# A change to a kernel

A Trainium2 kernel in raw Bass. Each change is traced through the code before it is run; then its result is given, and at the end why.

## The inputs

The reference program's inputs, by name, type and shape:

~~~text
x: float32 [12500, 64]
src: int32 [212500]
dst: int32 [212500]
edge_attr_64: float32 [212500, 64]
L0_gnn_W: float32 [64, 128]
L0_gnn_attn_l: float32 [2, 64]
L0_gnn_attn_r: float32 [2, 64]
L0_gnn_bn_gamma: float32 [64]
L0_gnn_bn_beta: float32 [64]
L1_gnn_W1: float32 [64, 64]
L1_gnn_a1s: float32 [64]
L1_gnn_a1d: float32 [64]
L1_gnn_b1: float32 [64]
L1_gnn_W2: float32 [64, 64]
L1_gnn_a2s: float32 [64]
L1_gnn_a2d: float32 [64]
L1_gnn_b2: float32 [64]
L1_gnn_W3: float32 [64, 64]
L1_gnn_a3s: float32 [64]
L1_gnn_a3d: float32 [64]
L1_gnn_b3: float32 [64]
~~~

## The kernel

This version passes the check below. Parts that the changes do not touch are left out, as marked.

~~~python
from contextlib import ExitStack
import concourse.bass as bass
from concourse import mybir
F32 = mybir.dt.float32
I32 = mybir.dt.int32
BF16 = mybir.dt.bfloat16
ALU = mybir.AluOpType
ACT = mybir.ActivationFunctionType
AX = mybir.AxisListType
P = 128
D = 64
ROWS = 125
NB = P
CUTS = 5
Q = 16
CAP = P * Q
GROUP = 4
BANK = 512
CHUNKS = -(-Q // GROUP)
RING = 4
SLOPE = 0.2
EPS = 1e-5
BIG = float(2 ** 80)
ROW = D + 3
INTS = 4
FLOATS = 2
def bcast(ap, axis, count):
    wide = ap.unsqueeze(axis)
    shape = list(wide.shape)
    shape[axis] = count
    return wide.to_broadcast(shape)
def chunk_cols(g):
    return range(g * GROUP, min((g + 1) * GROUP, Q))
class Constants:
    def __init__(self, nc, ctx):
        def sb(name, shape, dt=F32):
            return ctx.enter_context(nc.sbuf_tensor(name, shape, dt))
        self.ident = sb("ident", [P, P])
        self.ones = sb("ones", [P, P])
        self.iota_nodes = sb("iota_nodes", [P, NB])
        self.lag = sb("lag", [P, P])
# ... lines 42 to 47 stand in the diff
    def sem(self, name):
        self.taken.append(self.nc.alloc_semaphore(name=name))
        return self.taken[-1]
# ... lines 51 to 54 left out
def wait_apart(eng, sem, value, passed):
    eng.wait_ge(sem, value)
    eng.sem_inc(passed, 1)
def own_steps(eng, chain, base=0):
    count = {}
    def step(ins, signal=None):
        signal, before = (chain, base) if signal is None else (signal, 0)
        count[id(signal)] = count.get(id(signal), 0) + 1
        ins.then_inc(signal, 1)
        eng.wait_ge(signal, before + count[id(signal)])
    step.taken = lambda: count[id(chain)]
    return step
def list_units(nc, con, dst, unit_ints, unit_floats, n_nodes, n_edges, make_nodes):
# ... lines 68 to 72 left out
    SUMS = 5
    assert rows * row_len == n_edges and dst.shape[0] >= groups * CAP
    assert SUMS * (per_part + 1) <= BANK and blocks <= groups <= P and groups < 256
    with ExitStack() as ctx:
        def sb(name, shape, dt=F32):
            return ctx.enter_context(nc.sbuf_tensor(name, shape, dt))
# ... lines 79 to 117 left out
        sem = con.sem
        dst_loaded, stored = sem("dst_loaded"), sem("list_stored")
# ... lines 120 to 125 left out
        with nc.Block() as block:
# ... lines 127 to 260 left out
            def _(te):
# ... lines 262 to 269 left out
                for c in range(per_part + 1):
                    ins = te.matmul(ps_sums[:, SUMS * c:SUMS * (c + 1)],
# ... lines 272 to 279 left out
        self.ve, self.n, self.step = ve, nodes, own_steps(ve, nodes.chain)
# ... lines 281 to 284 left out
        ve, n = self.ve, self.n
# ... lines 286 to 292 left out
        ve, n = self.ve, self.n
# ... lines 294 to 297 left out
        ve, n = self.ve, self.n
# ... lines 299 to 303 left out
class FirstNodes:
    def __init__(self, nc, con, ctx, x, x_nodes, attn_l, attn_r, w, table, heads):
        def sb(name, shape, dt=F32):
            return ctx.enter_context(nc.sbuf_tensor(name, shape, dt))
        def ps(name):
            return ctx.enter_context(nc.psum_tensor(name, [P, BANK], F32))
        sem = con.sem
        self.con, self.x, self.attn, self.w, self.table, self.heads = con, x, (attn_l, attn_r), w, table, heads
# ... lines 312 to 318 left out
        self.small = [sb(f"n0_small{k}", [ROWS, nb])[:, :] for k in range(3)]
# ... lines 320 to 329 left out
        self.turned, self.turned_copied, self.multiplied, self.products_copied, self.stored = (
            sem("n0_turned"), sem("n0_turned_copied"), sem("n0_multiplied"), sem("n0_products_copied"),
            sem("n0_stored"))
# ... lines 333 to 357 left out
        step = own_steps(ve, self.w_made)
# ... lines 359 to 407 left out
    def tensor(self, te, first, last):
        if first == 0:
            te.wait_ge(self.w_made, 5)
        for g in range(first, last):
            if g < self.groups:
# ... lines 413 to 416 left out
                for j in range(GROUP // 2):
                    b = g * GROUP + 2 * j
                    ins = te.transpose(self.ps_t[g % 2][:, j * ROWS:(j + 1) * ROWS],
# ... lines 420 to 422 left out
            if g >= 1:
# ... lines 424 to 426 left out
                for j in range(GROUP // 2):
                    at = 2 * j * self.width
                    ins = te.matmul(self.ps_o[(g - 1) % 2][0:ROWS, at:at + 2 * self.width],
# ... lines 430 to 443 left out
class MiddleNodes:
    def __init__(self, nc, con, ctx, x, gamma, beta, w, a_src, a_dst):
        def sb(name, shape, dt=F32):
            return ctx.enter_context(nc.sbuf_tensor(name, shape, dt))
        self.nc, self.con, self.x = nc, con, x
# ... lines 449 to 468 left out
    def run(self, h_rows, x_rows, table):
        nc, con, nb, chunks, groups = self.nc, self.con, self.nb, self.chunks, self.groups
# ... lines 471 to 482 left out
        with ExitStack() as ctx:
            def sb(name, shape, dt=F32):
                return ctx.enter_context(nc.sbuf_tensor(name, shape, dt))
# ... lines 486 to 505 left out
            turned, turned_copied, multiplied, products_scaled, stored = (
                sem("n1_turned"), sem("n1_turned_copied"), sem("n1_multiplied"), sem("n1_products_scaled"),
                sem("n1_stored"))
            with nc.Block() as block:
# ... lines 510 to 579 left out
                def _(ac):
# ... lines 581 to 593 left out
                    def scale_products(g):
# ... lines 595 to 597 left out
                        for j in range(GROUP):
                            b = g * GROUP + j
                            ins = ac.activation(rows_out[:, b, 1:ROW], ps_o[g % 2][0:ROWS, j * width:(j + 1) * width],
# ... lines 601 to 621 left out
                def _(te):
# ... lines 623 to 625 left out
                    for c in range(chunks):
                        te.wait_ge(h_loaded[c], 16)
                        for cols in wide(self.cols(c).start, self.cols(c).stop):
                            ins = sum_blocks(ps_mean, hs, cols, cols.start == 0, cols.stop == nb)
                    ins.then_inc(summed, 1)
                    for c in range(chunks):
                        te.wait_ge(squared, c + 1)
                        for cols in wide(self.cols(c).start, self.cols(c).stop):
                            ins = sum_blocks(ps_var, sq, cols, cols.start == 0, cols.stop == nb)
                    ins.then_inc(var_summed, 1)
                    te.wait_ge(w_made, 7)
                    for g in range(groups + 1):
                        if g < groups:
# ... lines 639 to 642 left out
                            for j in range(GROUP // 2):
                                b = g * GROUP + 2 * j
                                ins = te.transpose(ps_t[g % 2][:, j * ROWS:(j + 1) * ROWS],
                                                   hs[:, b:b + 2, :].rearrange("p t d -> p (t d)"),
                                                   con.ident[0:ROWS, 0:ROWS])
                            ins.then_inc(turned, 1)
                        if g >= 1:
# ... lines 650 to 652 left out
                            for j in range(GROUP // 2):
                                at = 2 * j * width
                                ins = te.matmul(ps_o[(g - 1) % 2][0:ROWS, at:at + 2 * width],
                                                h_t[(g - 1) % 2][:, j * ROWS:(j + 1) * ROWS], pair_w[:, :])
                            ins.then_inc(multiplied, 1)
def heads_layer(nc, con, name, units, src, dst, table, out, middle, edge_attr, attn_l, w_out):
# ... lines 659 to 663 left out
    PARTS = 3
    PAIRS = Q // 2
    TURN_BANKS = 2
    IN_PSUM = GROUP
    HALVED = (Q - IN_PSUM) // 3
    IOTA_AT = P
    assert HALVED == IN_PSUM
    RESULT_AT, PROJ_AT, CARRY_AT = heads * part, heads * part + NB, heads * part + NB + D
    MAX_AT = BANK // 2
    MAX_IN_AT = Q * PARTS * vals
    assert CARRY_AT + heads * part <= BANK and MAX_IN_AT + heads <= MAX_AT
    with ExitStack() as ctx:
        def sb(tag, shape, dt=F32):
            return ctx.enter_context(nc.sbuf_tensor(f"{name}_{tag}", shape, dt))
        def ps(tag):
            return ctx.enter_context(nc.psum_tensor(f"{name}_{tag}", [P, BANK], F32))
        def sem(tag):
            return con.sem(f"{name}_{tag}")
# ... lines 682 to 685 left out
        def before(h, by=1):
# ... lines 687 to 690 left out
        idx = ring(sb, "idx", [P, Q], I32)
        dst_ids = ring(sb, "dst_ids", [P, Q], I32)
        rows_in = ring(sb, "rows_in", [P, Q, row])
# ... lines 694 to 699 left out
        mask = sb("mask", [P, Q, NB], BF16)
# ... lines 701 to 735 left out
        int_loaded, idx_loaded, meta_loaded, own_loaded, gathered, stored, edges_loaded = (
            ring(sem, tag) for tag in ("int_loaded", "idx_loaded", "meta_loaded", "own_loaded",
                                      "gathered", "stored", "edges_loaded"))
# ... lines 739 to 744 stand in the diff
        local_made, onehot_built, turned, onehot_copied, mask_made, unit_used = (
            sem("local_made"), sem("onehot_built"), sem("turned"), sem("onehot_copied"), sem("mask_made"),
            sem("unit_used"))
        pairs_turned, pairs_copied, scored, scores_copied, scores_ready = (
            sem("pairs_turned"), sem("pairs_copied"), sem("scored"), sem("scores_copied"), sem("scores_ready"))
        masked_made, columns_maxed, maxima_turned = (
            sem("masked_made"), sem("columns_maxed"), sem("maxima_turned"))
        split_made, expanded, logits_made, weights_made, rescaled = (
            sem("split_made"), sem("expanded"), sem("logits_made"), sem("weights_made"), sem("rescaled"))
# ... lines 754 to 756 left out
        def last_round(eng):
            last = eng.value_load(con.last_unit[0:1, 0:1], min_val=0, max_val=unit_ints.shape[0] - 2 * RING)
            return eng.snap(last // RING)
        def unit_rounds(eng):
            return eng.snap(last_round(eng) + 1)
        with nc.Block() as block:
            @block.sync
            def _(sp):
                def node0_of(ints):
                    return sp.value_load(ints[0:1, 0:1], min_val=0, max_val=table.shape[0] - NB)
                def load_window(tile, array, edge0, loaded):
                    window = array[bass.ds(edge0, CAP)]
                    if len(array.shape) == 1:
                        sp.dma_start(tile[:, :], window.rearrange("(p t) -> p t", p=P)).then_inc(loaded, 16)
                    else:
                        sp.dma_start(tile[:, :, :], window.rearrange("(p t) d -> p t d", p=P)).then_inc(loaded, 16)
                def wait_used(sem, value, wait):
                    if wait:
                        wait_apart(sp, sem, value, passed_sp)
                def load_unit(u, h, k, wait):
                    wait_used(gathered[h], 16 * Q * k, wait)
                    load_int(u, h)
                    wait_apart(sp, int_loaded[h], 16 * k + 16, passed_sp)
                    node0 = node0_of(unit_int[h])
                    edge0 = sp.value_load(unit_int[h][0:1, 1:2], min_val=0, max_val=src.shape[0] - CAP)
                    load_edges(u, h, k, wait, node0, edge0)
                def load_int(u, h):
                    sp.dma_start(unit_int[h][:, :], unit_ints[bass.ds(u, 1), :]).then_inc(int_loaded[h], 16)
                def load_edges(u, h, k, wait, node0, edge0):
                    load_window(idx[h], src, edge0, idx_loaded[h])
                    wait_used(local_made, RING * k + h + 1 - RING, wait)
                    load_window(dst_ids[h], dst, edge0, meta_loaded[h])
                    sp.dma_start(unit_par[h][:, :], unit_floats[bass.ds(u, 1), :].to_broadcast([P, FLOATS])
                                 ).then_inc(meta_loaded[h], 16)
                    wait_used(unit_used, RING * k + h + 1 - RING, wait)
                    sp.dma_start(own[h][:, :], table[bass.ds(node0, NB), :]).then_inc(own_loaded[h], 16)
                    wait_used(rows_weighted, RING * k + h + 2 - RING, wait or h == RING - 1)
# ... lines 794 to 797 left out
                def store(u, h, k):
# ... lines 799 to 801 left out
                    wait_apart(sp, stored[before(h)], 16 * k + 32 + 16 * (h > 0), passed_sp)
                    wait_apart(sp, out_made, u + 4, passed_sp)
                    sp.dma_start(out[bass.ds(node0, NB), :], out_sb[h][:, :]).then_inc(stored[h], 16)
                for h in range(RING):
                    sp.sem_inc(stored[h], 32)
# ... lines 807 to 810 left out
                rounds = sp.snap(last + 1)
# ... lines 812 to 814 left out
                                 ).then_inc(w_loaded, 16)
                sp.dma_start(al[:, :], attn_l.rearrange("h d -> (h d)").partition_broadcast(P)
                             ).then_inc(w_loaded, 16)
# ... lines 818 to 823 stand in the diff
                        store(h - 2, h - 2, 0)
                with sp.Fori(0, last) as i:
                    for h in range(RING):
                        n = sp.snap(RING * i + RING + h)
                        load_unit(n + RING, h, i + 2, True)
                        store(sp.snap(RING * i + RING - 2 + h), before(h, 2), sp.snap(i + 1) if h >= 2 else i)
# ... lines 830 to 835 stand in the diff
                    wait_apart(sp, own_loaded[h], 16 * rounds + 16, passed_sp)
                    if h == 0:
                        wait_apart(sp, store_int_loaded[0], 32 * rounds + 16, passed_sp)
                    wait_apart(sp, edges_loaded[h], 16 * rounds + 16, passed_sp)
                    wait_apart(sp, stored[h], 16 * rounds + 32, passed_sp)
            @block.gpsimd
            def _(gp):
                rounds = unit_rounds(gp)
                def gather(h, t):
                    gp.indirect_dma_start(rows_in[h][:, t, :], None, table[:, :],
                                          bass.IndirectOffsetOnAxis(ap=idx[h][:, t:t + 1], axis=0)
                                          ).then_inc(gathered[h], 16)
                with gp.Fori(0, rounds) as i:
                    for h in range(RING):
                        gp.wait_ge(rows_taken[h], i + 1)
                        wait_apart(gp, idx_loaded[h], 16 * i + 16, passed_gp)
# ... lines 852 to 854 left out
            def _(ve):
                rounds = unit_rounds(ve)
                STEPS = 24
                for h in range(RING):
                    ve.sem_inc(rows_taken[h], 1)
# ... lines 860 to 870 left out
                def localize(k, h):
                    ve.wait_ge(meta_loaded[h], 32 * k + 32)
# ... lines 873 to 875 left out
                    ve.tensor_scalar(dst_local[:, :], dst_ids[h][:, :], unit_par[h][:, 0:1], None,
                                     ALU.subtract).then_inc(local_made, 1)
# ... lines 878 to 881 left out
                def take_rows(i, h, n):
                    ve.wait_ge(gathered[h], 16 * Q * i + 16 * Q)
# ... lines 884 to 889 left out
                def begin(i, h, step):
                    ve.wait_ge(own_loaded[h], 16 * i + 16)
                    step(ve.tensor_copy(node_vals[:, 0:heads], own[h][:, D + heads:row]))
                    ve.sem_inc(unit_used, 1)
                def head_max(n, hd, step):
# ... lines 895 to 902 left out
                    ve.sem_inc(columns_maxed, 1)
                def finish(n, step):
# ... lines 905 to 910 left out
                    ve.tensor_scalar(result[:, D:2 * D], acc[:, part:part + D], inverse[:, 1:2], None,
                                     ALU.mult).then_inc(result_made, 1)
# ... lines 913 to 981 left out
            def _(ac):
# ... lines 983 to 989 left out
                def copy_pairs(n):
                    ac.wait_ge(pairs_turned, n + 1)
                    for j0 in range(0, PAIRS, GROUP):
                        j1 = min(j0 + GROUP, PAIRS)
                        ins = ac.activation(
# ... lines 995 to 1027 left out
                def make_masked(n, hd):
                    for t in range(Q):
                        tile = ps_masked[hd][:, t, :] if t < IN_PSUM else masked[:, hd, t - IN_PSUM, :]
                        ins = ac.activation(tile, mask[:, t, :], ACT.Identity, bias=scores_sum[:, t, hd:hd + 1])
# ... lines 1032 to 1037 left out
                with ac.Fori(0, rounds) as i:
                    for h in range(RING):
# ... lines 1040 to 1054 left out
                        ac.activation(weights, logits[:, :, :], ACT.Exp).then_inc(weights_made, 1)
                        ac.activation(rescale[h][:, :], rescale[h][:, :], ACT.Exp).then_inc(rescaled, 1)
# ... lines 1057 to 1063 left out
            def _(te):
                rounds = unit_rounds(te)
                def turn_pairs(n, k, h):
# ... lines 1067 to 1069 left out
                    for j in range(PAIRS):
                        ins = te.transpose(ps_turn[j // GROUP][:, j % GROUP * P:(j % GROUP + 1) * P],
                                           edges[h][:, 2 * j:2 * j + 2, :].rearrange("p t d -> p (t d)"),
                                           con.ident[:, :])
                    ins.then_inc(pairs_turned, 1)
                def score_pairs(n):
# ... lines 1076 to 1078 left out
                    for j in range(PAIRS):
                        at = 2 * heads * j
                        ins = te.matmul(ps_scores[:, at:at + 2 * heads], pairs_t[:, j, :], pair_w[:, :])
                    ins.then_inc(scored, 1)
                def turn_onehot(n, h, chunks):
                    te.wait_ge(onehot_built, n + 1)
                    te.wait_ge(pairs_copied, n + 1)
                    for g in chunks:
                        if g >= TURN_BANKS:
                            te.wait_ge(onehot_copied, CHUNKS * n + g - TURN_BANKS + 1)
                        for t in chunk_cols(g):
                            ins = te.transpose(ps_turn[g % TURN_BANKS][0:NB, t % GROUP * P:(t % GROUP + 1) * P],
                                               onehot[h][:, t, :], con.ident[:, :])
                        ins.then_inc(turned, 1)
                def turn_result(n, h):
                    te.wait_ge(out_made, n + 1)
                    wait_apart(te, result_made, n + 1, passed_te)
                    te.matmul(carry_ps, shift_mat[before(h)][:, :], acc[:, :])
                    te.transpose(result_ps, result[:, :], con.ident[0:NB, 0:NB]).then_inc(result_turned, 1)
                def project(n):
                    te.wait_ge(result_copied, n + 1)
                    te.matmul(proj_ps, result_t[:, :], w_heads[:, :]).then_inc(projected, 1)
                def aggregate(n, h):
                    te.wait_ge(out_made, n + 2)
                    te.wait_ge(rows_weighted, n + 1)
                    for t in range(Q):
                        ins = te.matmul(acc_ps, onehot[h][:, t, :], weighted[:, t, :], start=t == 0, stop=t == Q - 1)
                    ins.then_inc(aggregated, 1)
                te.sem_inc(aggregated, 2)
# ... lines 1108 to 1113 left out
                with te.Fori(0, rounds) as i:
                    for h in range(RING):
# ... lines 1116 to 1120 left out
                        for hd in range(heads):
                            ins = te.transpose(ps_edge[0:NB, MAX_AT + hd * P:MAX_AT + (hd + 1) * P],
                                               column_max[:, hd, :], con.ident[:, :])
                        ins.then_inc(maxima_turned, 1)
                        turn_result(n, h)
                        te.wait_ge(split_made, n + 1)
                        for t in range(Q):
                            te.matmul(ps_edge[:, PARTS * vals * t:PARTS * vals * (t + 1)],
# ... lines 1129 to 1132 left out
                        project(n)
                        turn_pairs(n + 2, i + (h >= 2), before(h, 2))
                        aggregate(n, before(h))
                n = te.snap(RING * rounds)
                turn_result(n, 0)
                project(n)
                aggregate(n, RING - 1)
                turn_result(te.snap(n + 1), 1)
                project(te.snap(n + 1))
def plain_layer(nc, con, name, units, src, dst, table, out, bias, residual=None, last_rows=None, next_weights=None):
    unit_ints, unit_floats = units
    part = D + 1
    src_at, dst_at = part, part + 1
# ... lines 1146 to 1151 stand in the diff
    IOTA_AT, MROW_AT, MAX_AT, MAX_IN_AT = 0, P, 2 * P, 3 * P
    PROJ_AT, CARRY_AT = P, P
    with ExitStack() as ctx:
        def sb(tag, shape, dt=F32):
            return ctx.enter_context(nc.sbuf_tensor(f"{name}_{tag}", shape, dt))
        def ps(tag, banks=1):
            return ctx.enter_context(nc.psum_tensor(f"{name}_{tag}", [P, banks * BANK], F32))
        def sem(tag):
            return con.sem(f"{name}_{tag}")
# ... lines 1161 to 1166 left out
        def before(h, by=1):
            return (h - by) % RING
        unit_int = ring(sb, "unit_int", [1, INTS], I32)
        store_int = [sb(f"store_int{k}", [1, INTS], I32) for k in range(2)]
        unit_par = ring(sb, "unit_par", [P, FLOATS])
        idx = ring(sb, "idx", [P, Q], I32)
        dst_ids = ring(sb, "dst_ids", [P, Q], I32)
        rows_all = sb("rows_in", [P, RING, Q, ROW])
        rows_in = [rows_all[:, k, :, :] for k in range(RING)]
# ... lines 1176 to 1179 left out
        mask = two(sb, "mask", [P, Q, NB])
        score_sb = sb("score_sb", [P, THIRD, NB])
        small = sb("small", [P, Q - THIRD, NB])
        prob = two(sb, "prob", [P, Q, NB])
# ... lines 1184 to 1202 left out
        ps_score = ps("ps_score", -(-(Q - THIRD) * NB // BANK))
        ps_max, ps_er, ps_sums, ps_out = ps("ps_max"), ps("ps_er"), two(ps, "ps_sums"), ps("ps_out")
        score_ps = ps_score[:, 0:(Q - THIRD) * NB].rearrange("p (t n) -> p t n", n=NB)
        iota, max_row = (ps_max[:, at:at + NB] for at in (IOTA_AT, MROW_AT))
        maxima = ps_max[0:NB, MAX_AT:MAX_AT + P]
        er_row = ps_er[:, 0:NB]
        carried_max = ps_max[0:NB, MAX_IN_AT:MAX_IN_AT + 1]
# ... lines 1210 to 1230 stand in the diff
            last = eng.value_load(con.last_unit[0:1, 0:1], min_val=0, max_val=unit_ints.shape[0] - 2 * RING)
            return eng.snap(last // RING)
        def unit_rounds(eng):
            return eng.snap(last_round(eng) + 1)
        with nc.Block() as block:
            @block.sync
            def _(sp):
                def node0_of(ints):
                    return sp.value_load(ints[0:1, 0:1], min_val=0, max_val=table.shape[0] - NB)
                def load_window(tile, array, edge0, loaded):
                    sp.dma_start(tile[:, :], array[bass.ds(edge0, CAP)].rearrange("(p t) -> p t", p=P)
                                 ).then_inc(loaded, 16)
                def wait_used(sem, value, wait):
# ... lines 1244 to 1250 stand in the diff
                    edge0 = sp.value_load(unit_int[h][0:1, 1:2], min_val=0, max_val=src.shape[0] - CAP)
                    load_edges(u, h, k, wait, node0, edge0)
# ... lines 1253 to 1259 stand in the diff
                    sp.dma_start(unit_par[h][:, :], unit_floats[bass.ds(u, 1), :].to_broadcast([P, FLOATS])
                                 ).then_inc(meta_loaded[h], 16)
                    sp.dma_start(own[h][:, :], table[bass.ds(node0, NB), :]).then_inc(own_loaded[h], 16)
                def load_residual(n, h):
                    if residual is not None:
                        node0 = node0_of(unit_int[h])
                        if not isinstance(n, int) or n >= 2:
                            wait_apart(sp, out_made, n, passed_sp)
                        sp.dma_start(res_sb[h][:, :], residual[bass.ds(node0, NB), :]
                                     ).then_inc(res_loaded[h], 16)
# ... lines 1270 to 1272 left out
                def store(u, h, k):
# ... lines 1274 to 1280 left out
                        last0 = sp.value_load(store_int[h % 2][0:1, 3:4], min_val=0, max_val=2 * NB)
                    wait_apart(sp, stored[before(h)], k16 * k + 2 * k16 + k16 * (h > 0), passed_sp)
                    wait_apart(sp, out_made, u + OFF, passed_sp)
# ... lines 1284 to 1289 stand in the diff
                last = last_round(sp)
                rounds = sp.snap(last + 1)
                sp.dma_start(bias_sb[:, :], bias.partition_broadcast(NB)).then_inc(w_loaded, 16)
                if next_weights:
                    load_extended(sp, ext, *next_weights, w_loaded)
                for h in range(RING):
                    sp.sem_inc(stored[h], 32 * STORES)
                for h in range(RING - 2, RING):
                    sp.sem_inc(res_loaded[h], 16)
                for h in range(1, RING):
                    load_unit(h, h, 0, False)
                sp.wait_ge(int_loaded[0], 16)
# ... lines 1302 to 1306 left out
                with sp.Fori(0, last) as i:
                    for h in range(RING):
# ... lines 1309 to 1311 left out
                        store(sp.snap(RING * i + RING - 2 + h), before(h, 2), sp.snap(i + 1) if h >= 2 else i)
                for h in range(2, RING):
                    store(sp.snap(RING * last + h), h, last)
                for h in range(RING):
                    wait_apart(sp, idx_loaded[h], 16 * rounds + 16, passed_sp)
                    wait_apart(sp, meta_loaded[h], 32 * rounds + 32, passed_sp)
                    wait_apart(sp, own_loaded[h], 16 * rounds + 16, passed_sp)
                    if h == 0:
                        wait_apart(sp, store_int_loaded[0], 32 * rounds + 16, passed_sp)
                    wait_apart(sp, stored[h], 16 * STORES * rounds + 32 * STORES, passed_sp)
                if residual is not None:
                    sp.dma_start(out[N_OUT - NB:N_OUT, :], last_rows[NB:2 * NB, :]).then_inc(last_stored, 16)
                    sp.wait_ge(last_stored, 16)
            @block.gpsimd
            def _(gp):
                rounds = unit_rounds(gp)
# ... lines 1328 to 1336 stand in the diff
                        gp.wait_ge(aggregated, n + OFF - RING + 1)
                        wait_apart(gp, idx_loaded[h], 16 * i + 16, passed_gp)
                        for t in range(Q):
                            gather(h, t)
            @block.vector
# ... lines 1342 to 1347 stand in the diff
                step = own_steps(ve, state_set)
                step(ve.memset(acc_in[:, :], 0.0))
# ... lines 1350 to 1354 left out
                step(ve.memset(prob[1][:, :, :], 0.0))
                step(ve.memset(sums[0], 0.0))
                step(ve.tensor_copy(iota, con.iota_nodes[:, :]))
                if residual is not None:
                    step(ve.memset(res_sb[RING - 2][:, :], 0.0))
                    step(ve.memset(res_sb[RING - 1][:, :], 0.0))
                    ve.sem_inc(out_made, 1)
# ... lines 1362 to 1364 left out
                def localize(k, h):
                    ve.wait_ge(meta_loaded[h], 32 * k + 32)
                    ve.tensor_scalar(dst_local[:, :], dst_ids[h][:, :], unit_par[h][:, 0:1], None,
                                     ALU.subtract).then_inc(local_made, 1)
# ... lines 1369 to 1375 left out
                def finish(i, h, n, step):
# ... lines 1377 to 1385 left out
                    ve.scalar_tensor_tensor(result[:, :], acc[:, 1:part], inverse[:, 0:1], bias_sb[:, :],
                                            ALU.mult, ALU.add).then_inc(result_made, 1)
                    if residual is not None:
                        ve.wait_ge(result_made, n + 1)
                        ve.wait_ge(res_loaded[k], 16 * i + 16)
                        ve.wait_ge(stored[k], 16 * STORES * (i + 1 + (h >= 2)))
                        ve.tensor_tensor(out_sb[k][:, :], result[:, :], res_sb[k][:, :], ALU.add
                                         ).then_inc(out_made, 1)
                def begin_sums(h, n, step):
                    row = self_row[(h - 1) % 2]
                    ve.wait_ge(acc_turned, n + 1)
                    step(ve.tensor_tensor(acc_in[:, :], row[:, :], carried[h % 2], ALU.add))
                def make_shift(k, h):
                    ve.wait_ge(meta_loaded[h], 32 * k + 32)
                    ve.tensor_scalar(shift_mat[h % 2][:, :], con.lag[:, :], unit_par[h][0:NB, 1:2], None, ALU.is_equal)
                def begin(i, h, step):
# ... lines 1402 to 1404 left out
                    ve.wait_ge(own_loaded[h], 16 * i + 16)
                    step(ve.tensor_tensor(self_max[:, :], own[h][:, src_at:src_at + 1], own[h][:, dst_at:dst_at + 1],
                                          ALU.add))
                    step(ve.scalar_tensor_tensor(self_max[:, :], self_max[:, :], SLOPE, self_max[:, :],
                                                 ALU.mult, ALU.max))
                    step(ve.scalar_tensor_tensor(max_before[:, :], self_max[:, :], fresh[:, 0:1], carried_max,
                                                 ALU.mult, ALU.add))
# ... lines 1412 to 1432 stand in the diff
                    step(ve.scalar_tensor_tensor(max_unit[:, :], max_unit[:, :], SLOPE, max_unit[:, :],
# ... lines 1434 to 1445 stand in the diff
                with ve.Fori(0, rounds) as i:
                    for h in range(RING):
                        n = ve.snap(RING * i + h)
                        step = own_steps(ve, chain, ve.snap(n * STEPS))
# ... lines 1450 to 1455 left out
                n = ve.snap(RING * rounds)
                step = own_steps(ve, chain, ve.snap(n * STEPS))
                finish(rounds, 0, n, step)
                begin_sums(0, n, step)
                finish(rounds, 1, ve.snap(n + 1), step)
            @block.scalar
            def _(ac):
                rounds = unit_rounds(ac)
                def widen_er(n, k, h):
                    ac.wait_ge(own_loaded[h], 16 * k + 16)
                    if not isinstance(n, int):
# ... lines 1467 to 1473 left out
                def copy_out(i, h, n):
                    if residual is None:
                        k = before(h, 2)
                        ac.wait_ge(projected, n + 1)
# ... lines 1478 to 1507 stand in the diff
                    n = ac.snap(RING * rounds + h)
                    copy_result(n)
                    copy_out(rounds, h, n)
            @block.tensor
            def _(te):
                rounds = unit_rounds(te)
                def turn_er(n):
                    te.wait_ge(er_made, n + 1)
                    if not isinstance(n, int):
                        te.wait_ge(mask_made, n)
                    te.transpose(er_row, er_wide[:, :], con.ident[0:NB, 0:NB]).then_inc(er_turned, 1)
                def project(n):
                    if residual is None:
                        te.wait_ge(result_copied, n + 1)
                        te.matmul(ps_proj, result_t[:, :], ext[0][:, :]
                                  ).then_inc(projected, 1)
                def turn_result(n):
                    if residual is None:
                        te.wait_ge(out_made, n + 1)
                        wait_apart(te, result_made, n + 1, passed_te)
                        te.transpose(ps_result, result[:, :], con.ident[0:NB, 0:NB]).then_inc(result_turned, 1)
# ... lines 1529 to 1539 stand in the diff
                te.wait_ge(rows_set, 1)
                te.wait_ge(state_set, 13 if next_weights else 11)
                if next_weights:
                    te.wait_ge(w_made, 4)
                turn_er(0)
                with te.Fori(0, te.snap(RING // 2 * rounds)) as i:
                    for h in range(2):
# ... lines 1547 to 1571 stand in the diff
    groups = -(-n_edges // CAP)
    grid = -(-(blocks * groups + 2 * RING) // P) * P
    rows = n_nodes + NB
    def dram(name, shape, dt=F32):
        return nc.dram_tensor(name, shape, dt).ap()
    unit_ints, unit_floats = dram("unit_ints", (grid, INTS), I32), dram("unit_floats", (grid, FLOATS))
# ... lines 1578 to 1581 left out
    with ExitStack() as ctx:
        con = Constants(nc, ctx)
        con.pads = [t[n_nodes:rows, :] for t in [h_in, x_mid] + tables]
# ... lines 1585 to 1592 left out
        for k, (bias, following) in enumerate(plain):
            con.end_phase()
            plain_layer(nc, con, f"plain{k}", units, src, dst, tables[k], tables[k + 1] if following else out,
                        bias, residual=None if following else x_mid, last_rows=last_rows,
# ... lines 1597 to 1616 left out
~~~

## The check

Each version is built for the chip and then run in the instruction-level simulator with its race detector on. The run must end, and the outputs must be finite and agree with the reference within bounds. A version can fail by a data race, a semaphore race, a deadlock, NaN or inf, wrong values, a read of memory that it has not written, or a refusal by the build. The simulator fills memory that was never written with NaN and refuses most reads of bytes that still belong to an earlier tile. The race detector takes semaphore waits and drains, with what follows from them, as order. Queue order serves between TensorE's matmuls and transposes, except in the row-tile case below; on another engine it does not order a compute instruction's write after an earlier compute instruction's read, whatever the distance. It also counts as data races, when nothing orders them, two engines on one PSUM bank and 32-partition quadrant, reads included; two matmuls from different row tiles of one tiling mode into one bank and quadrant; and two Pool instructions in which different Q7 cores both read or both write the same 16 partitions, the cores being counted from each operand's start partition. A wait on an engine's compute instruction covers its earlier compute instructions. Most reads of SBUF or PSUM bytes last written under another tensor's name are refused, padding included.

## Change 1, to the kernel above

~~~diff
--- before.py
+++ after.py
@@ -42,6 +42,7 @@
         self.node_id = sb("node_id", [P, 1])
         self.eps = sb("eps", [P, 1])
         self.last_unit = sb("last_unit", [1, 1], I32)
+        self.first_idx = sb("first_idx", [P, Q], I32)
         self.nc = nc
         self.taken = []
         self.pads = []
@@ -739,6 +740,7 @@
         rows_taken = ring(sem, "rows_taken")
         store_int_loaded = [sem(f"store_int_loaded{k}") for k in range(2)]
         w_loaded, w_made, state_set = sem("w_loaded"), sem("w_made"), sem("state_set")
+        first_loaded = sem("first_loaded")
         middle_loaded = sem("middle_loaded")
         chain = sem("chain")
         passed_sp, passed_gp, passed_te = sem("passed_sp"), sem("passed_gp"), sem("passed_te")
@@ -818,6 +820,7 @@
                 for h in range(1, RING):
                     load_unit(h, h, 0, False)
                 middle_count = middle.load(sp, middle_loaded)
+                load_window(con.first_idx, src, 0, first_loaded)
                 for h in range(RING):
                     load_unit(RING + h, h, 1, True)
                     if h >= 2:
@@ -830,6 +833,7 @@
                 for h in range(2, RING):
                     store(sp.snap(RING * last + h), h, last)
                 sp.wait_ge(middle_loaded, middle_count)
+                sp.wait_ge(first_loaded, 16)
                 for h in range(RING):
                     wait_apart(sp, idx_loaded[h], 16 * rounds + 16, passed_sp)
                     wait_apart(sp, meta_loaded[h], 32 * rounds + 32, passed_sp)
@@ -1146,6 +1150,8 @@
     out_cols = D if residual is not None else ROW
     OFF = RING
     HALF, REST = Q // 2, 12
+    EARLY = REST
+    PARTS = slice(0, GROUP), slice(GROUP, HALF), slice(HALF, Q)
     THIRD = Q // 4
     STORES = 2 if residual is not None else 1
     N_OUT = out.shape[0]
@@ -1210,21 +1216,22 @@
         sums = [t[0:NB, 0:part] for t in ps_sums]
         carried = [t[0:NB, CARRY_AT:CARRY_AT + part] for t in ps_sums]
         ps_result, ps_proj = ps_out[0:D, 0:NB], ps_out[0:NB, PROJ_AT:PROJ_AT + ROW - 1]
-        int_loaded, idx_loaded, meta_loaded, own_loaded, gathered, stored, res_loaded = (
+        int_loaded, idx_loaded, meta_loaded, own_loaded, gathered, gathered_last, stored, res_loaded = (
             ring(sem, tag) for tag in ("int_loaded", "idx_loaded", "meta_loaded", "own_loaded",
-                                      "gathered", "stored", "res_loaded"))
+                                      "gathered", "gathered_last", "stored", "res_loaded"))
         store_int_loaded = [sem(f"store_int_loaded{k}") for k in range(2)]
         w_loaded, w_made, state_set = sem("w_loaded"), sem("w_made"), sem("state_set")
         chain = sem("chain")
         passed_sp, passed_gp, passed_te = sem("passed_sp"), sem("passed_gp"), sem("passed_te")
         local_made, mask_made, unit_used = sem("local_made"), sem("mask_made"), sem("unit_used")
         er_made, er_turned = sem("er_made"), sem("er_turned")
-        scored, tops_made, shrunk, scores_taken = sem("scored"), sem("tops_made"), sem("shrunk"), sem("scores_taken")
+        scored_early, scored, tops_made, shrunk, scores_taken = (
+            sem("scored_early"), sem("scored"), sem("tops_made"), sem("shrunk"), sem("scores_taken"))
         columns_maxed, maxima_turned = sem("columns_maxed"), sem("maxima_turned")
         max_made, max_turned = sem("max_made"), sem("max_turned")
         logits_made, weights_made, rescaled = sem("logits_made"), sem("weights_made"), sem("rescaled")
         aggregated, acc_turned, acc_carried = sem("aggregated"), sem("acc_turned"), sem("acc_carried")
-        last_stored, rows_set = sem("last_stored"), sem("rows_set")
+        last_stored, rows_set, first_copied = sem("last_stored"), sem("rows_set"), sem("first_copied")
         result_made, result_turned, result_copied, projected, out_made = (
             sem("result_made"), sem("result_turned"), sem("result_copied"), sem("projected"), sem("out_made"))
         def last_round(eng):
@@ -1244,7 +1251,8 @@
                     if wait:
                         wait_apart(sp, sem, value, passed_sp)
                 def load_unit(u, h, k, wait):
-                    wait_used(gathered[h], 16 * Q * k, wait)
+                    wait_used(gathered[h], 16 * EARLY * k, wait)
+                    wait_used(gathered_last[h], 16 * (Q - EARLY) * k, wait)
                     load_int(u, h)
                     wait_apart(sp, int_loaded[h], 16 * k + 16, passed_sp)
                     node0 = node0_of(unit_int[h])
@@ -1253,7 +1261,8 @@
                 def load_int(u, h):
                     sp.dma_start(unit_int[h][:, :], unit_ints[bass.ds(u, 1), :]).then_inc(int_loaded[h], 16)
                 def load_edges(u, h, k, wait, node0, edge0):
-                    load_window(idx[h], src, edge0, idx_loaded[h])
+                    if not isinstance(u, int) or u > 0:
+                        load_window(idx[h], src, edge0, idx_loaded[h])
                     wait_used(local_made, RING * k + h + 1 - RING, wait)
                     load_window(dst_ids[h], dst, edge0, meta_loaded[h])
                     wait_used(unit_used, RING * k + h + 1 - RING, wait)
@@ -1284,6 +1293,7 @@
                     sp.dma_start(out[bass.ds(node0, NB), :], out_sb[h][:, :]).then_inc(stored[h], 16)
                     if residual is not None:
                         sp.dma_start(last_rows[bass.ds(last0, NB), :], out_sb[h][:, :]).then_inc(stored[h], 16)
+                sp.sem_inc(idx_loaded[0], 16)
                 load_edges(0, 0, 0, False, 0, 0)
                 load_int(0, 0)
                 load_store_int(0, 0)
@@ -1328,9 +1338,8 @@
                 def gather(h, t):
                     gp.indirect_dma_start(rows_in[h][:, t, :], None, table[:, :],
                                           bass.IndirectOffsetOnAxis(ap=idx[h][:, t:t + 1], axis=0)
-                                          ).then_inc(gathered[h], 16)
-                gp.memset(rows_in[RING - 1][:, :, :], 0.0).then_inc(rows_set, 1)
-                gp.wait_ge(rows_set, 1)
+                                          ).then_inc(gathered[h] if t < EARLY else gathered_last[h], 16)
+                gp.wait_ge(first_copied, 1)
                 with gp.Fori(0, rounds) as i:
                     for h in range(RING):
                         n = gp.snap(RING * i + h)
@@ -1342,6 +1351,8 @@
             def _(ve):
                 rounds = unit_rounds(ve)
                 STEPS = 17
+                ve.tensor_copy(idx[0][:, :], con.first_idx[:, :]).then_inc(first_copied, 1)
+                ve.memset(rows_in[RING - 1][:, :, :], 0.0).then_inc(rows_set, 1)
                 ve.wait_ge(w_loaded, 4 * 16 if next_weights else 16)
                 if next_weights:
                     make_extended(ve, own_steps(ve, w_made), ext)
@@ -1412,21 +1423,19 @@
                     step(ve.tensor_scalar(row[:, :], own[h][:, 0:part], fresh[:, 0:1], None, ALU.mult))
                     ve.sem_inc(unit_used, 1)
                 def weigh(i, n, h, step):
-                    ve.wait_ge(scored, n + 1)
+                    tile = prob[h % 2]
+                    ve.wait_ge(scored_early, n + 1)
                     step(ve.tensor_tensor(top[:, :, :], score_sb[:, :, :], score_ps[:, 0:THIRD, :], ALU.max))
                     step(ve.tensor_tensor(top[:, :, :], top[:, :, :], score_ps[:, THIRD:2 * THIRD, :], ALU.max))
+                    step(ve.scalar_tensor_tensor(tile[:, 0:THIRD, :], score_sb[:, :, :], SLOPE, score_sb[:, :, :],
+                                                 ALU.mult, ALU.max))
+                    ve.wait_ge(scored, n + 1)
                     ve.tensor_tensor(top[:, :, :], top[:, :, :], score_ps[:, 2 * THIRD:3 * THIRD, :], ALU.max
                                      ).then_inc(tops_made, 1)
                     ve.wait_ge(tops_made, n + 1)
                     step(ve.tensor_tensor(top[:, 0:2, :], top[:, 0:2, :], top[:, 2:4, :], ALU.max))
                     ve.tensor_tensor(column_max[:, :], top[:, 0, :], top[:, 1, :], ALU.max
                                      ).then_inc(columns_maxed, 1)
-                    tile = prob[h % 2]
-                    step(ve.scalar_tensor_tensor(tile[:, 0:THIRD, :], score_sb[:, :, :], SLOPE, score_sb[:, :, :],
-                                                 ALU.mult, ALU.max))
-                    ve.wait_ge(shrunk, n + 1)
-                    ve.tensor_tensor(tile[:, THIRD:Q, :], small[:, :, :], score_ps, ALU.max).then_inc(scores_taken, 1)
-                    begin_sums(h, n, step)
                     make_shift(i + (h == RING - 1), after(h))
                     ve.wait_ge(maxima_turned, n + 1)
                     step(ve.tensor_reduce(max_unit[:, :], maxima, AX.X, ALU.max))
@@ -1434,12 +1443,17 @@
                                                  ALU.mult, ALU.max))
                     ve.tensor_tensor(max_wide[:, :], max_before[:, :].to_broadcast([NB, P]),
                                      max_unit[:, :].to_broadcast([NB, P]), ALU.max).then_inc(max_made, 1)
+                    begin_sums(h, n, step)
+                    ve.wait_ge(shrunk, n + 1)
+                    ve.tensor_tensor(tile[:, THIRD:Q, :], small[:, :, :], score_ps, ALU.max).then_inc(scores_taken, 1)
                     ve.wait_ge(max_made, n + 1)
                     step(ve.tensor_tensor(rescale[h][:, :], max_before[:, :], max_wide[:, 0:1], ALU.subtract))
                     ve.wait_ge(max_turned, n + 1)
                     ve.wait_ge(scores_taken, n + 2)
-                    ve.tensor_tensor(tile[:, :, :], tile[:, :, :], bcast(max_row, 1, Q), ALU.subtract
-                                     ).then_inc(logits_made, 1)
+                    for cols in PARTS:
+                        count = cols.stop - cols.start
+                        ve.tensor_tensor(tile[:, cols, :], tile[:, cols, :], bcast(max_row, 1, count), ALU.subtract
+                                         ).then_inc(logits_made, 1)
                 localize(0, 0)
                 make_shift(0, 0)
                 build_mask(0, 0, step)
@@ -1478,30 +1492,36 @@
                         ac.wait_ge(stored[k], 16 * i + 16 + 16 * (h >= 2))
                         ac.activation(out_sb[k][:, 1:ROW], ps_proj, ACT.Copy
                                       ).then_inc(out_made, 1)
+                def score(h, tiles):
+                    for t in tiles:
+                        ins = ac.activation(score_sb[:, t, :] if t < THIRD else score_ps[:, t - THIRD, :],
+                                            mask[h % 2][:, t, :], ACT.Identity,
+                                            bias=rows_in[h][:, t, src_at:src_at + 1])
+                    return ins
                 if residual is None:
                     ac.sem_inc(out_made, 1)
                     ac.wait_ge(state_set, 13)
                 ac.sem_inc(rescaled, 2)
-                ac.sem_inc(weights_made, 1)
+                ac.sem_inc(weights_made, len(PARTS))
                 ac.sem_inc(scores_taken, 1)
                 widen_er(0, 0, 0)
                 with ac.Fori(0, rounds) as i:
                     for h in range(RING):
                         n = ac.snap(RING * i + h)
                         widen_er(n + 1, i + (h == RING - 1), after(h))
-                        ac.wait_ge(gathered[h], 16 * Q * i + 16 * Q)
                         ac.wait_ge(mask_made, n + 1)
                         ac.wait_ge(scores_taken, n + 1)
-                        for t in range(Q):
-                            ins = ac.activation(score_sb[:, t, :] if t < THIRD else score_ps[:, t - THIRD, :],
-                                                mask[h % 2][:, t, :], ACT.Identity,
-                                                bias=rows_in[h][:, t, src_at:src_at + 1])
-                        ins.then_inc(scored, 1)
+                        ac.wait_ge(gathered[h], 16 * EARLY * i + 16 * EARLY)
+                        score(h, range(0, EARLY)).then_inc(scored_early, 1)
+                        ac.wait_ge(gathered_last[h], 16 * (Q - EARLY) * i + 16 * (Q - EARLY))
+                        score(h, range(EARLY, Q)).then_inc(scored, 1)
                         ac.wait_ge(tops_made, n + 1)
                         ac.activation(small[:, :, :], score_ps, ACT.Copy, scale=SLOPE).then_inc(shrunk, 1)
                         copy_result(n)
-                        ac.wait_ge(logits_made, n + 1)
-                        ac.activation(prob[h % 2][:, :, :], prob[h % 2][:, :, :], ACT.Exp).then_inc(weights_made, 1)
+                        for k, cols in enumerate(PARTS):
+                            ac.wait_ge(logits_made, len(PARTS) * n + k + 1)
+                            ac.activation(prob[h % 2][:, cols, :], prob[h % 2][:, cols, :], ACT.Exp
+                                          ).then_inc(weights_made, 1)
                         ac.activation(rescale[h][:, :], rescale[h][:, :], ACT.Exp).then_inc(rescaled, 1)
                         copy_out(i, h, n)
                 for h in range(2):
@@ -1529,11 +1549,14 @@
                 def turn_sums(n, h):
                     wait_apart(te, result_made, n + 1, passed_te)
                     te.matmul(carried[h % 2], shift_mat[(h - 1) % 2][:, :], acc[:, :]).then_inc(acc_turned, 1)
-                def aggregate(slot, h, cols):
-                    for t in cols:
+                def aggregate(n, slot, h, tiles):
+                    for t in tiles:
+                        for k, cols in enumerate(PARTS):
+                            if t == cols.start:
+                                te.wait_ge(weights_made, len(PARTS) * n + k + 1)
                         rows = rows_all[:, bass.ds(slot, 1), t, 0:part].rearrange("p s d -> p (s d)")
                         ins = te.matmul(sums[h % 2], prob[h % 2][:, t, :], rows, start=t == 0, stop=t == Q - 1)
-                    if Q - 1 in cols:
+                    if Q - 1 in tiles:
                         ins.then_inc(aggregated, 1)
                 te.sem_inc(aggregated, OFF - 1)
                 te.sem_inc(result_turned, 1)
@@ -1547,25 +1570,25 @@
                         n = te.snap(2 * i + h)
                         slot = te.snap((n + RING - 1) % RING)
                         turn_er(n + 1)
-                        te.wait_ge(weights_made, n + 1)
-                        aggregate(slot, h - 1, range(0, HALF))
+                        aggregate(n, slot, h - 1, range(0, HALF))
                         turn_sums(n, h)
                         turn_result(n)
                         te.wait_ge(columns_maxed, n + 1)
                         te.transpose(maxima, column_max[:, :], con.ident[:, :]).then_inc(maxima_turned, 1)
-                        aggregate(slot, h - 1, range(HALF, REST))
+                        aggregate(n, slot, h - 1, range(HALF, REST))
                         te.wait_ge(max_made, n + 1)
                         te.matmul(carried_max, shift_mat[(h + 1) % 2][:, :], max_wide[:, 0:1])
                         te.transpose(max_row, max_wide[:, :], con.ident[0:NB, 0:NB]).then_inc(max_turned, 1)
                         project(n)
-                        aggregate(slot, h - 1, range(REST, Q))
+                        aggregate(n, slot, h - 1, range(REST, Q))
                 n = te.snap(RING * rounds)
                 turn_sums(n, 0)
-                te.wait_ge(weights_made, n + 1)
-                aggregate(RING - 1, 1, range(Q))
-                for k in range(2):
-                    turn_result(te.snap(n + k))
-                    project(te.snap(n + k))
+                turn_result(n)
+                aggregate(n, RING - 1, 1, range(0, HALF))
+                project(n)
+                aggregate(n, RING - 1, 1, range(HALF, Q))
+                turn_result(te.snap(n + 1))
+                project(te.snap(n + 1))
 def graph_network(nc, n_nodes, n_edges, x, src, dst, edge_attr, w0, attn_l, attn_r, gamma, beta, w1, a1s,
                   a1d, b1, w2, a2s, a2d, b2, w3, a3s, a3d, b3, out):
     blocks = -(-n_nodes // NB)
~~~

### Trace

**Step 1. The hunks.**
- Constants: new SBUF `first_idx` [P, Q] I32, 64 bytes per partition.
- Heads layer: semaphore `first_loaded`; SP loads `con.first_idx` from `src` at 0 and waits for 16 near its end.
- Plain constants: `EARLY` = 12, `PARTS` = 0:4, 4:8, 8:16.
- Semaphores: `gathered_last` ring, `scored_early`, `first_copied`.
- SP: `load_unit` waits on both gather counts; unit 0 skips the `idx` load; `sem_inc(idx_loaded[0], 16)`.
- Pool: the gather increment is split; the memset of `rows_in[3]` moves to Vector; Pool waits on `first_copied`.
- Vector start: the copy into `idx[0]` and the memset.
- `weigh`: early maxima, early write of `tile[:, 0:4]`, `begin_sums` and the `scores_taken` write moved later, subtraction in three parts.
- Scalar: scoring in two runs, exp in three parts, `weights_made` seeded with 3.
- Tensor: `aggregate` waits per part; the tail is reordered.

**Step 2. `first_idx`.** SP waits `first_loaded` 16 inside the heads block, so the data has landed before the plain layers. Its window is `src[0:2048]` as "(p t)", the same window that `load_edges(0, 0, 0, False, 0, 0)` took. The Vector copy has int32 on both sides, which suits node ids of this kind. Pool gathers only after `first_copied` 1 and `idx_loaded[0]` 16. The next DMA into `idx[0]` (unit 4) waits `gathered[0]` 192 and `gathered_last[0]` 64, thus after those reads.

**Step 3. Can a gather overtake the moved memset of `rows_in[3]`?** Pool no longer waits on `rows_set`. At n = 3 it waits `aggregated` for 3+4-4+1 = 4. The seed is `OFF - 1` = 3, so one real aggregation is needed, and Tensor runs that only after `te.wait_ge(rows_set, 1)`. That orders memset, Tensor read and gather.

**Step 4. Gather counts.** Per unit, 12 DMAs add 192 to `gathered[h]` and 4 add 64 to `gathered_last[h]`. Scalar waits 192(i+1) and 64(i+1), both full counts. Tiles 0..11 are scored from columns 0..11, so the early run reads only landed columns.

**Step 5. Score banks.** `score_ps` holds 12 tiles of 128 floats: tiles 4..7 in its first bank, 8..11 in the second, 12..15 in the third. After `scored_early`, Vector reads the first two while Scalar writes the third. The third is read after `scored`. Scalar's shrink over all three waits `tops_made`, and Vector returns to `score_ps` after `shrunk`. No shared bank at one time.

**Step 6. Does the early write to `prob[h % 2]` meet Tensor's read for unit n-2?** `weigh(n)` waits `maxima_turned` n+1, whose transpose follows `turn_sums(n)`, which waits `result_made` n+1 from `finish(n)`. So `finish(n)` must precede `weigh(n)`. It consumes the sums of unit n-2; its own wait stands in left-out lines. The old code wrote this slice ahead of its `acc_turned` wait as well, so the write does not newly cross that wait.

**Step 7. Parts.** `weights_made` is 3 at the start, so n = 0 waits 1, 2, 3. Unit 0 raises 4, 5, 6, and iteration 1 waits 4, 5, 6. At n = 5 the waits are 16, 17, 18, raised by unit 4 (3+12+1..3). `logits_made` for unit n is 3n+1..3n+3, matching Scalar. The starts 0, 4, 8 fall inside the ranges 0:8 and 8:12.

**Step 8. Step count.** `weigh` had eight `step` calls on `chain`, counting `begin_sums`: two tops, one top pair, the slope, sums, reduce, slope of max, rescale. It still has eight, so `STEPS` = 17 stands.

**Step 9. What went with the moved `begin_sums`?** It carries `ve.wait_ge(acc_turned, n + 1)`. Formerly the order was `begin_sums(h, n, step)` and then `make_shift(i + (h == RING - 1), after(h))`. Now `make_shift` comes straight after `columns_maxed`, and the `acc_turned` wait stands after `max_made`.
`make_shift` writes `shift_mat[h % 2]` of its argument, so here `shift_mat[(h + 1) % 2]`. Tensor's `turn_sums(n, h)` reads `shift_mat[(h - 1) % 2]` and raises `acc_turned`. These are the same buffer: for n = 0, h = 0 both are `shift_mat[1]`; for n = 1, both are `shift_mat[0]`; for n = 5 (Vector h = 1, Tensor h = 1) both are `shift_mat[0]`.

**Step 10. Does another wait order that read before that write?** Vector's waits in `weigh(n)` before `make_shift`:
- `scored_early` and `scored` n+1. Scalar raised these before `copy_result(n)`, which follows them in its loop, so its wait on this iteration's result turn is not inherited. Scalar's printed waits there are mask, `scores_taken`, gathers and `own_loaded`.
- The gathers of unit n need `aggregated` n+1, reached in Tensor iteration n-3.
- `tops_made` is Vector's own.
- `meta_loaded` inside `make_shift` concerns the loads of the next unit, whose printed waits concern earlier use.

The mask and er chain reaches at most `turn_er(n + 1)`, which Tensor issues before `turn_sums(n)`. `finish(n)` raises `result_made` n+1, which `turn_sums(n)` waits for, so a wait before that increment cannot cover it; the lines printed after it wait on `result_made`, `res_loaded` and `stored` only. Three lines of `begin` are left out; it takes no n, and nothing printed gives it such a wait. `maxima_turned` would cover the read, but its wait follows `make_shift`.

**Step 11. Concrete first meeting.** At n = 5 Tensor waits for the first two exp parts of unit 4, runs eight matmuls, then reads `shift_mat[0]` in `turn_sums(5)`. Vector may rewrite it for unit 6 as soon as unit 5 is scored. Engines run independently, and only a semaphore orders them. Timing may usually favour the read, yet no order exists: a write after an unordered read in SBUF.

**Step 12. The rest of the move.** `begin_sums` reads `carried[h % 2]`, while Tensor's concurrent `aggregate` uses the other `ps_sums` bank. Iteration n+1 writes this bank after `weights_made` 3n+4, which needs logits made after `begin_sums`. In the tail, `project(n)` has `turn_result(n)` ahead of it, and `turn_result(n+1)` needs `out_made` after `project(n)`; no cycle appears.

**Step 13. Weighing.** Counts, banks and the new index path close. The unordered Vector write of `shift_mat` against Tensor's `turn_sums` read occurs in every unit, starting with the first. The residual doubt is the left-out lines of `begin` and the loop. The forecast is a reported data race on `shift_mat`.

Verdict before the run: it fails with a data race (chance of passing: 6 in 100).

### Result

The version failed with a data race.

~~~text
RaceCondition: Single-core race (core 0)
WRITE(plain0_shift_mat1) without proper synchronization with prior op READ(plain0_shift_mat1) which is PE instruction #7667, but this WRITE is only synchronized with PE instructions through #7658.
Prior Instruction I-6087 :  PE Matmult out=[dt.float32@plain0_ps_sums0_set+128:[[512, 128], [1, 65]]] in=[dt.float32@plain0_acc_set:[[65, 128], [1, 65]], dt.float32@plain0_shift_mat1_set:[[128, 128], [1, 128]]] start_tensor_calc=True stop_tensor_calc=True tile_size=(128, 128) tile_position=(0, 0)  update:S[plain0_acc_turned]++1
Current Instruction I-5322 : DVE TensorScalarPtr wait:S[plain0_meta_loaded1]>=R[DVE_tmp_5237] out=[dt.float32@plain0_shift_mat1_set:[[128, 128], [1, 128]]] in=[dt.float32@lag_set:[[128, 128], [1, 128]], dt.float32@plain0_unit_par1_set+1:[[2, 128], [1, 1]]] op0=AluOpType.is_equal reverse0=False op1=AluOpType.bypass reverse1=False apply_transpose=False is_tensor_scalar_addr=False is_scalar_tensor_tensor=False is_tensor_tensor_scan=False negate_second_output=False 
~~~

## Trying a fix

Steps 9 to 11 found it. PE #7667 is `turn_sums` reading `plain0_shift_mat1`; DVE is ordered only through #7658, which fits `turn_er(n + 1)` ahead of eight `aggregate` matmuls. `plain0_unit_par1` marks `make_shift`. It must follow that read yet precede `max_made`, which releases the `carried_max` matmul on the new matrix.

~~~diff
--- before.py
+++ after.py
@@ -1437,6 +1437,6 @@
                     ve.tensor_tensor(column_max[:, :], top[:, 0, :], top[:, 1, :], ALU.max
                                      ).then_inc(columns_maxed, 1)
+                    ve.wait_ge(maxima_turned, n + 1)
                     make_shift(i + (h == RING - 1), after(h))
-                    ve.wait_ge(maxima_turned, n + 1)
                     step(ve.tensor_reduce(max_unit[:, :], maxima, AX.X, ALU.max))
                     step(ve.scalar_tensor_tensor(max_unit[:, :], max_unit[:, :], SLOPE, max_unit[:, :],
~~~

The transpose that raises `maxima_turned` n+1 follows `turn_sums(n)` on Tensor, so its wait covers the read. `columns_maxed` already releases that transpose, and `make_shift` still precedes `max_made`, so no cycle and no stale matrix should arise. `STEPS` stays 17, and `begin_sums` keeps its later place. The remaining risk is a second race among the split waits or left-out lines, hidden by this first stop. Chance of passing: 85 in 100.

The patched version passed the check.

The run confirms that the check accepts the new order, on a version not run on a chip. The patch cures the fault: `maxima_turned` is raised behind the read, so its wait supplies the missing order. It keeps the late `begin_sums`, but gives up the overlap of `make_shift` with the transpose of the maxima. A `ve.wait_ge(acc_turned, n + 1)` ahead of `make_shift` could mend it too.

## Why change 1 failed

The deciding rule comes from the check: a write needs a wait that covers the other engine's earlier read. Before the change the `acc_turned` wait inside `begin_sums` stood ahead of `make_shift` and supplied it.

A chip can be harmed: the Trainium skill's page "Trainium Architecture — The Big Picture" says that engines run in parallel and synchronise only through semaphores. An early write would give the carry matmul the next unit's shift matrix. How often that would happen was not measured.

The trace in hindsight. The forecast was right. Step 9 decided it, by listing the wait that left with `begin_sums`; step 10 tested the other printed waits and named `maxima_turned` as the one that would cover the read. Both steps hold. Step 11 is wrong in one detail: it calls n = 5 the first meeting, although the same pair already meets at n = 0, as steps 9 and 13 say. The report names `plain0_shift_mat1` and `plain0_unit_par1`, which belong to Vector's h = 0, not to the h = 1 of n = 5.

Steps 6 and 10 leaned on left-out lines: the wait in `finish`, part of `begin`, the mask lines. The result settles the doubt about `begin` and the loop: nothing hidden there orders the reported pair. The patched version keeps the index path, the gather split, the three parts, the early `prob` write and the late `begin_sums`, so what the trace closed for those, step 12 included, stands under the check. The trace named no second fault, and the run showed none.

To carry over. When a helper call is moved, list the waits inside it and check every later read or write that relied on them: each needs its order from those waits or from others. Here `acc_turned`, inside `begin_sums`, also guarded the shift matrix that `make_shift` rewrites.
